# A change to a kernel

A Trainium2 kernel in Tile for eight cores. Each change is traced through the code before it is run; then its result is given, and at the end why.

## The reference

~~~python
import numpy as np
import jax
import jax.numpy as jnp
def _softmax(x, axis=-1):
    return jax.nn.softmax(x, axis=axis)
def _gelu(x):
    return jax.nn.gelu(x, approximate=True)
def _silu(x):
    return jax.nn.silu(x)
def _sigmoid(x):
    return jax.nn.sigmoid(x)
def _layernorm(x, axis=-1, eps=1e-05):
    m = jnp.mean(x, axis=axis, keepdims=True)
    v = jnp.var(x, axis=axis, keepdims=True)
    return (x - m) / jnp.sqrt(v + eps)
def _scatter_add(tgt, idx, src, axis=0):
    return tgt.at[idx].add(src)
def _segment_sum(src, seg, n):
    return jax.ops.segment_sum(src, seg, n)
kernel_name = 'mk_macaron_d1_jaxref_r8_d07b52'
def setup_float32(seed: int=0):
    np.random.seed(seed)
    _w = jnp.asarray
    def _L0_attn_setup():
        import jax, jax.numpy as jnp
        import numpy as np
        import math
        DIM = 128
        NUM_HEADS = 16
        BATCH = 2
        SEQ = 256
        def _get_attention_slopes(n):
            def pow2_slopes(n):
                start = 2 ** (-2 ** (-(math.log2(n) - 3)))
                return [start * start ** i for i in range(n)]
            if math.log2(n).is_integer():
                return pow2_slopes(n)
            c = 2 ** math.floor(math.log2(n))
            return pow2_slopes(c) + _get_attention_slopes(2 * c)[0::2][:n - c]
        key = jax.random.key(0)
        k1, k2, k3 = jax.random.split(key, 3)
        x = jax.random.normal(k1, (BATCH, SEQ, DIM), dtype=jnp.float32)
        w_qkv = jax.random.normal(k2, (DIM, 3 * DIM), dtype=jnp.float32) / np.sqrt(DIM)
        w_proj = jax.random.normal(k3, (DIM, DIM), dtype=jnp.float32) / np.sqrt(DIM)
        return {'x': x, 'w_qkv': w_qkv, 'w_proj': w_proj}
    _L0_attn_in = _L0_attn_setup()
    def _L0_ffn_setup():
        import jax, jax.numpy as jnp
        import numpy as np
        D_MODEL = 128
        HIDDEN = 256
        E_ROUTED = 14
        E_SHARED = 2
        TOP_K = 2
        EPS = 1e-09
        RMS_EPS = 1.1920929e-07
        def _ffn(xn, rw, W1, W2):
            ms = jnp.mean(xn * xn, axis=-1, keepdims=True)
            h = xn * jax.lax.rsqrt(ms + RMS_EPS) * rw
            return jax.nn.silu(h @ W1) @ W2
        key = jax.random.key(0)
        ks = jax.random.split(key, 9)
        B, T = (2, 128)
        x = jax.random.normal(ks[0], (B, T, D_MODEL), dtype=jnp.float32)
        router_w = jax.random.normal(ks[1], (D_MODEL, E_ROUTED), dtype=jnp.float32) * 0.006
        rms_w = jnp.ones((E_ROUTED, D_MODEL), dtype=jnp.float32)
        w1 = jax.random.normal(ks[2], (E_ROUTED, D_MODEL, HIDDEN), dtype=jnp.float32) * 0.02
        w2 = jax.random.normal(ks[3], (E_ROUTED, HIDDEN, D_MODEL), dtype=jnp.float32) * 0.02
        rms_w_s = jnp.ones((E_SHARED, D_MODEL), dtype=jnp.float32)
        w1_s = jax.random.normal(ks[4], (E_SHARED, D_MODEL, HIDDEN), dtype=jnp.float32) * 0.02
        w2_s = jax.random.normal(ks[5], (E_SHARED, HIDDEN, D_MODEL), dtype=jnp.float32) * 0.02
        return {'x': x, 'router_w': router_w, 'rms_w': rms_w, 'w1': w1, 'w2': w2, 'rms_w_s': rms_w_s, 'w1_s': w1_s, 'w2_s': w2_s}
    _L0_ffn_in = _L0_ffn_setup()
    _d = {'L0_attn_x': _L0_attn_in['x'], 'L0_attn_w_qkv': _L0_attn_in['w_qkv'], 'L0_attn_w_proj': _L0_attn_in['w_proj'], 'L0_ffn_router_w': _L0_ffn_in['router_w'], 'L0_ffn_rms_w': _L0_ffn_in['rms_w'], 'L0_ffn_w1': _L0_ffn_in['w1'], 'L0_ffn_w2': _L0_ffn_in['w2'], 'L0_ffn_rms_w_s': _L0_ffn_in['rms_w_s'], 'L0_ffn_w1_s': _L0_ffn_in['w1_s'], 'L0_ffn_w2_s': _L0_ffn_in['w2_s']}
    _x0 = _d['L0_attn_x']
    _d['L0_attn_x'] = jax.random.normal(jax.random.fold_in(jax.random.key(0), 1), (4, 1024, 128), dtype=_x0.dtype)
    del _x0
    return _d
def reference_float32(L0_attn_x, L0_attn_w_qkv, L0_attn_w_proj, L0_ffn_router_w, L0_ffn_rms_w, L0_ffn_w1, L0_ffn_w2, L0_ffn_rms_w_s, L0_ffn_w1_s, L0_ffn_w2_s):
    def _L0_attn_ref(x, w_qkv, w_proj):
        import jax, jax.numpy as jnp
        import numpy as np
        import math
        DIM = 128
        NUM_HEADS = 16
        BATCH = 2
        SEQ = 256
        def _get_attention_slopes(n):
            def pow2_slopes(n):
                start = 2 ** (-2 ** (-(math.log2(n) - 3)))
                return [start * start ** i for i in range(n)]
            if math.log2(n).is_integer():
                return pow2_slopes(n)
            c = 2 ** math.floor(math.log2(n))
            return pow2_slopes(c) + _get_attention_slopes(2 * c)[0::2][:n - c]
        B, N, D = x.shape
        H = NUM_HEADS
        Dh = D // H
        qkv = x @ w_qkv
        q, k, v = jnp.split(qkv, 3, axis=-1)
        split_heads = lambda t: t.reshape(B, N, H, Dh).transpose(0, 2, 1, 3)
        q, k, v = (split_heads(q), split_heads(k), split_heads(v))
        scale = Dh ** (-0.5)
        att = jnp.einsum('bhnd,bhmd->bhnm', q, k) * scale
        slopes = jnp.asarray(_get_attention_slopes(H), dtype=att.dtype)
        pos_bias = slopes[None, :, None, None] * jnp.arange(N, dtype=att.dtype)[None, None, None, :]
        att = att + pos_bias
        big_neg = jnp.finfo(att.dtype).min
        causal = jnp.tril(jnp.ones((N, N), dtype=bool))[None, None]
        att = jnp.where(causal, att, big_neg)
        att = jax.nn.softmax(att, axis=-1)
        out = jnp.einsum('bhnm,bhmd->bhnd', att, v)
        out = out.transpose(0, 2, 1, 3).reshape(B, N, D)
        return out @ w_proj
    def _L0_ffn_ref(x, router_w, rms_w, w1, w2, rms_w_s, w1_s, w2_s):
        import jax, jax.numpy as jnp
        import numpy as np
        D_MODEL = 128
        HIDDEN = 256
        E_ROUTED = 14
        E_SHARED = 2
        TOP_K = 2
        EPS = 1e-09
        RMS_EPS = 1.1920929e-07
        def _ffn(xn, rw, W1, W2):
            ms = jnp.mean(xn * xn, axis=-1, keepdims=True)
            h = xn * jax.lax.rsqrt(ms + RMS_EPS) * rw
            return jax.nn.silu(h @ W1) @ W2
        B, T, D = x.shape
        N = B * T
        xf = x.reshape(N, D)
        gates = jax.nn.softmax(xf @ router_w, axis=-1)
        top_v, top_i = jax.lax.top_k(gates, TOP_K)
        masked = jnp.zeros_like(gates).at[jnp.arange(N)[:, None], top_i].set(top_v)
        masked = masked / (masked.sum(axis=-1, keepdims=True) + EPS)
        routed = jax.vmap(lambda rw_, W1_, W2_: _ffn(xf, rw_, W1_, W2_))(rms_w, w1, w2)
        routed_out = jnp.einsum('end,ne->nd', routed, masked)
        shared = jax.vmap(lambda rw_, W1_, W2_: _ffn(xf, rw_, W1_, W2_))(rms_w_s, w1_s, w2_s).sum(0)
        return (routed_out + shared).reshape(B, T, D)
    x = L0_attn_x
    x = x + 0.5 * _L0_ffn_ref(_layernorm(x, axis=-1), L0_ffn_router_w, L0_ffn_rms_w, L0_ffn_w1, L0_ffn_w2, L0_ffn_rms_w_s, L0_ffn_w1_s, L0_ffn_w2_s)
    x = x + _L0_attn_ref(_layernorm(x, axis=-1), L0_attn_w_qkv, L0_attn_w_proj)
    x = x + 0.5 * _L0_ffn_ref(_layernorm(x, axis=-1), L0_ffn_router_w, L0_ffn_rms_w, L0_ffn_w1, L0_ffn_w2, L0_ffn_rms_w_s, L0_ffn_w1_s, L0_ffn_w2_s)
    return x
_drawn_inputs = setup_float32
def setup_float32(seed=0):
    import zlib
    import numpy as np
    out = dict(_drawn_inputs(seed))
    spreads = {'L0_ffn_rms_w': (1.0, 0.6), 'L0_ffn_rms_w_s': (1.0, 0.6)}
    factors = {}
    for name, (base, spread) in spreads.items():
        noise = np.random.default_rng([zlib.crc32(name.encode()), seed]).standard_normal(out[name].shape)
        drawn = base * np.exp(spread * noise) if base else spread * noise
        out[name] = jnp.asarray(drawn.astype(out[name].dtype))
    for name, factor in factors.items():
        out[name] = (out[name] * factor).astype(out[name].dtype)
    return out
def setup_inputs():
    return {k: jnp.asarray(v).astype(jnp.bfloat16) for k, v in setup_float32(0).items()}
def reference(**inputs):
    out = reference_float32(**{k: v.astype(jnp.float32) for k, v in inputs.items()})
    return jax.tree.map(lambda v: v.astype(jnp.bfloat16), out)
~~~

## The kernel

This version passes the check below. Lines that stand in the diff are not repeated here, as marked.

~~~python
import math
import ml_dtypes
import numpy as np
import concourse.bass as bass
from concourse import mybir
from concourse.libnrt import PhysicalAddress, get_dma_mask_from_physical, logical_to_physical_core_id
F32 = mybir.dt.float32
BF16 = mybir.dt.bfloat16
U32 = mybir.dt.uint32
ACT = mybir.ActivationFunctionType
ALU = mybir.AluOpType
AX = mybir.AxisListType
EPS = 1e-5
RMS_EPS = 1.1920929e-07
GATE_EPS = 1e-9
NODE = 128
CHIP = 8
H, DH = 16, 8
SCALE = DH ** -0.5
def input_shard_spec():
    return {"L0_attn_x": (("core_a", "core_b"), None, None)}
def _bf(a):
    return np.asarray(a, np.float32).astype(ml_dtypes.bfloat16)
def _split3(v):
    v = np.asarray(v, np.float64)
    hi = _bf(v).astype(np.float64)
    mid = _bf(v - hi).astype(np.float64)
    lo = _bf(v - hi - mid).astype(np.float64)
    return hi, mid, lo
def _tables():
    slopes = np.array([2.0 ** (-0.5 * (i + 1)) for i in range(H)]) / SCALE
    hi, mid, lo = _split3(slopes)
    kc = np.zeros((2, 128, 8, 2, 64), np.float32)
    qc = np.zeros((2, 128, 512), np.float32)
    mk = np.zeros((2, 128, 64), np.float32)
    sc = np.zeros((128, 8), np.float32)
    u = np.arange(512)
    for par in range(2):
        tok_own = 2 * u + par
        tok_peer = 2 * u + 1 - par
        for r in range(4):
            for s, tok in enumerate((tok_own, tok_peer)):
                t2 = tok.reshape(8, 64)
                for j in range(3):
                    kc[par, 32 * r + 8 + j, :, s, :] = 8 * (t2 // 8)
                    kc[par, 32 * r + 11 + j, :, s, :] = t2 % 8
            for j in range(2):
                qc[par, 32 * r + 14 + j] = 128 * (u // 64) + 64
        w = np.arange(64)
        ktok = np.concatenate([2 * w + par, 2 * w + 1 - par])
        qtok = 2 * w + par
        mk[par] = (ktok[:, None] <= qtok[None, :])
    for g in range(4):
        for r in range(4):
            h = 4 * g + r
            for j in range(2):
                sc[32 * r + 8 + 3 * j, g] = hi[h]
                sc[32 * r + 9 + 3 * j, g] = mid[h]
                sc[32 * r + 10 + 3 * j, g] = lo[h]
                sc[32 * r + 14 + j, 4 + g] = -(hi, mid)[j][h]
    return kc.reshape(2, 128, 1024), qc, mk, sc
def kernel(tc, ins, outs):
    nc = tc.nc
    x_in = ins["L0_attn_x"]
    out = outs[0]
    kc_np, qc_np, mk_np, sc_np = _tables()
    kc_d = nc.inline_tensor(_bf(kc_np), name="kc_tab")
    qc_d = nc.inline_tensor(_bf(qc_np), name="qc_tab")
    mk_d = nc.inline_tensor(_bf(mk_np), name="mk_tab")
    sc_d = nc.inline_tensor(sc_np, name="sc_tab")
    idf_d = nc.inline_tensor(np.eye(128, dtype=np.float32), name="idf_tab")
    idb_d = nc.inline_tensor(_bf(np.eye(128)), name="idb_tab")
    misc_np = np.zeros((128, 24), np.float32)
# ... lines 74 to 80 stand in the diff
        tc.sbuf_pool(name="big", bufs=1) as bp,
        tc.sbuf_pool(name="work", bufs=2) as wp,
# ... lines 83 to 91 stand in the diff
        nc.sync.dma_start(xt[:], xv[bass.ds(par, 1)].squeeze(0))
        rms_b = cp.tile([16, 128], BF16, name="rms_b")
        nc.scalar.dma_start(rms_b[0:2, :], ins["L0_ffn_rms_w_s"][:])
        nc.scalar.dma_start(rms_b[2:16, :], ins["L0_ffn_rms_w"][:])
        idb = cp.tile([128, 128], BF16, name="idb")
        nc.scalar.dma_start(idb[:], idb_d[:])
        w1 = bp.tile([128, 16, 256], BF16, name="w1")
        w2 = bp.tile([128, 16, 2, 128], BF16, name="w2")
        nc.scalar.dma_start(w1[:, 0:2], ins["L0_ffn_w1_s"][:].rearrange("e d f -> d e f"))
        misc = cp.tile([128, 24], F32, name="misc")
        nc.scalar.dma_start(misc[:], misc_d[:])
        idf = cp.tile([128, 128], F32, name="idf")
        nc.scalar.dma_start(idf[:], idf_d[:])
        nc.sync.dma_start(w1[:, 2:6], ins["L0_ffn_w1"][0:4].rearrange("e d f -> d e f"))
        rw_b = cp.tile([128, 14], BF16, name="rw_b")
        nc.scalar.dma_start(rw_b[:], ins["L0_ffn_router_w"][:])
        nc.scalar.dma_start(w2[:, 0:2], ins["L0_ffn_w2_s"][:].rearrange("e (p c) d -> p e c d", c=2))
        for a, b in ((4, 10), (10, 14)):
            nc.sync.dma_start(w1[:, 2 + a:2 + b], ins["L0_ffn_w1"][a:b].rearrange("e d f -> d e f"))
        for a, b in ((0, 4), (4, 10), (10, 14)):
            nc.sync.dma_start(w2[:, 2 + a:2 + b], ins["L0_ffn_w2"][a:b].rearrange("e (p c) d -> p e c d", c=2))
        wqkv = bp.tile([128, 3, 4, 4, 8], BF16, name="wqkv")
        nc.sync.dma_start(wqkv[:], ins["L0_attn_w_qkv"][:].rearrange("d (t g r k) -> d t g r k", t=3, g=4, r=4))
        wpj = bp.tile([128, 128], BF16, name="wpj")
        nc.sync.dma_start(wpj[:], ins["L0_attn_w_proj"][:])
        kc = bp.tile([128, 2, 512], BF16, name="kc")
        nc.sync.dma_start(kc[:], kc_d[:].rearrange("two p (s n) -> two p s n", s=2)[bass.ds(par, 1)].squeeze(0))
        qc = bp.tile([128, 512], BF16, name="qc")
        nc.sync.dma_start(qc[:], qc_d[:][bass.ds(par, 1)].squeeze(0))
        mk = cp.tile([128, 64], BF16, name="mk")
        nc.sync.dma_start(mk[:], mk_d[:][bass.ds(par, 1)].squeeze(0))
        sc = cp.tile([128, 8], F32, name="sc")
        nc.sync.dma_start(sc[:], sc_d[:])
        warm = cp.tile([128, 512], BF16, name="warm")
        nc.vector.memset(warm[:], 0.0)
# ... lines 127 to 135 stand in the diff
        wqa = bp.tile([128, 2, 4, 4, 32], BF16, name="wqa")
        vaug = bp.tile([128, 8, 16, 32], BF16, name="vaug")
        hown = bp.tile([128, 2, 256], BF16, name="hown")
        hpeer = bp.tile([128, 2, 256], BF16, name="hpeer")
        kaug = [bp.tile([128, 2, 512], BF16, name="kaug%d" % g) for g in range(4)]
        qaug = [bp.tile([128, 512], BF16, name="qaug%d" % g) for g in range(4)]
# ... lines 142 to 294 stand in the diff
        def engines(src, dst, n, skip=0):
            free = get_dma_mask_from_physical(src, dst)
            got = [e for e in range(16) if free >> e & 1][skip:skip + n]
            assert len(got) == n, (src, dst, free)
            return sum(1 << e for e in got)
        def send_peer(cc, s):
            for arm in tc.SwitchCoreId([mybir.EngineType.Pool], n=NODE):
                me = arm.pa.phys
                base = arm.logical - arm.logical % CHIP
                peer = phys(base + ((arm.logical % CHIP) ^ 1))
                pa = PhysicalAddress.from_phys(peer)
                cc.remote_dma(
                    hpeer[:, s], hown[:, s], remote_sem=cc.sems[s], pid=pa.pnc, routing_id=pa.rid,
                    dma_engine_mask=engines(me, peer, 8),
                )
            cc.wait_inc(cc.sems[s], 8, acquire=[hpeer[:, s]])
        def send_root(cc, s, fin):
            for arm in tc.SwitchCoreId([mybir.EngineType.Pool], n=NODE):
                me = arm.pa.phys
                rank = arm.logical % CHIP
                root = phys(arm.logical - rank)
                pa = PhysicalAddress.from_phys(root)
                for t in range(2):
                    cc.remote_dma(
                        obuf[:, 2 * s + t, rank // 2, rank % 2], fin[:, t], remote_sem=cc.sems[2 + s], pid=pa.pnc, routing_id=pa.rid,
                        dma_engine_mask=engines(me, root, 4, 4 * t),
                    )
                if rank == 0:
                    cc.wait_inc(cc.sems[2 + s], 64, acquire=[obuf[:, 2 * s:2 * s + 2]])
        def ho(s):
            return hown[:, s].rearrange("p (a n) -> p a n", a=4)
        def hp(s):
            return hpeer[:, s].rearrange("p (a n) -> p a n", a=4)
        def do_q(s, g):
            qp = pm.tile([128, 256], F32, name="qp", tag="m")
            nc.tensor.matmul(qp[:], wqa[:, 0, g].rearrange("d r k -> d (r k)"), hown[:, s], start=True, stop=True)
            nc.vector.scalar_tensor_tensor(qaug[g][:, 256 * s:256 * s + 256], qp[:], sc[:, g:g + 1], qc[:, 256 * s:256 * s + 256], ALU.add, ALU.add)
        def do_k(s, g):
            kp = pm.tile([128, 4, 2, 64], F32, name="kp", tag="m")
            wk = wqa[:, 1, g].rearrange("d r k -> d (r k)")
            nc.tensor.matmul(kp[:, :, 0], wk, ho(s), start=True, stop=True)
            nc.tensor.matmul(kp[:, :, 1], wk, hp(s), start=True, stop=True)
            nc.vector.scalar_tensor_tensor(kaug[g][:, s], kp[:].rearrange("p a b n -> p (a b n)"), sc[:, 4 + g:5 + g], kc[:, s], ALU.add, ALU.add)
        def do_v(s):
            wv = wqkv[:, 2].rearrange("d g r k -> d (g r k)")
            vp = pm.tile([128, 4, 16, 8], F32, name="vp", tag="m")
            for i, hx in enumerate((ho(s), hp(s))):
                for b in range(4):
                    nc.tensor.matmul(vp[64 * i:64 * i + 64, b].rearrange("p h k -> p (h k)"), hx[:, b], wv, start=True, stop=True, tile_position=(0, 64 * i))
            nc.vector.tensor_copy(vaug[:, 4 * s:4 * s + 4, :, 0:8].rearrange("p b h k -> p (b h) k"), vp[:].rearrange("p b h k -> p (b h) k"))
        def g_qk(s, gs, first_v=False):
            for n, g in enumerate(gs):
                if not (s and g < 0):
                    do_k(s, g)
                yield
                if first_v and n == 0:
                    do_v(s)
                    yield
        def g_q(s, gs):
            for g in gs:
                do_q(s, g)
                yield
        def s_units(s, gs):
            b = 4 * s
            units = []
            for g in gs:
                for rp in range(2):
                    if s:
                        units.append((rp, 512, [(g, 0, 0, 256, 0), (g, 1, 0, 256, 256)], False))
                        units.append((rp, 512, [(g, 2, 0, 256, 0), (g, 3, 0, 256, 256)], False))
                    units.append((rp, 512, [
                        (g, b, 0, 256, 192), (g, b + 3, 192, 64, 0), (g, b + 2, 128, 64, 64), (g, b + 1, 64, 64, 128),
                        (g, b + 2, 192, 64, 448)], True))
            for rp in range(2):
                units.append((rp, 256, [(gs[0], b + 1, 128, 128, 0), (gs[1], b + 1, 128, 128, 128)], False))
            return units
        def attention(hooks):
            units = []
            for s in range(2):
                for gs in ((0, 1), (2, 3)):
                    us = s_units(s, gs)
                    for n, u in enumerate(us):
                        units.append((s, gs, n, len(us), u))
            accs = {}
            done = {}
            seen = set()
# ... lines 381 to 405 stand in the diff
                    for j in range(2):
                        r = 2 * rp + j
                        ks = kaug[g][32 * r:32 * r + 16, kb // 4, 128 * (kb % 4):128 * (kb % 4) + 128]
                        nc.tensor.matmul(
                            S[:, j, o:o + w], ks, qaug[g][32 * r:32 * r + 16, 256 * s + q0:256 * s + q0 + w],
                            start=True, stop=True, tile_position=(32 * r, 0),
                        )
                P = pp_.tile([128, 2, 512], BF16, name="P")
                nc.scalar.activation(P[:, :, 0:wid], S[:, :, 0:wid], ACT.Exp, scale=SCALE)
                if masked:
# ... lines 416 to 444 stand in the diff
            pp = pm.tile([128, 2, 128], F32, name="pp", tag="m")
            for t in range(2):
                nc.tensor.matmul(pp[:, t], oT[:, t], wpj[:], start=True, stop=True)
            nc.vector.tensor_tensor(x2[:, 2 * s:2 * s + 2], pp[:], x1[:, 2 * s:2 * s + 2], ALU.add)
            yield
        def chain(*gens):
            for g in gens:
                yield from g
        nc.gpsimd.memset(obuf[:], 0.0)
        ov = out[:].rearrange("b (t p q) d -> p t b (q d)", t=4, q=2)
        ENG = {mybir.EngineType.Activation, mybir.EngineType.PE, mybir.EngineType.DVE}
# ... lines 456 to 586 stand in the diff
                    else:
                        lag = min(n - 6, 5)
                    while len(held) > lag:
                        flush(held.pop(0))
                    if n < 8:
                        next(f, None)
                while held:
                    flush(held.pop(0))
            for s in range(2):
                send_root(cc, s, fin[s])
                for t in range(2 * s, 2 * s + 2):
                    nc.sync.dma_start(ov[:, t], obuf[:, t].rearrange("p b q d -> p b (q d)"))
~~~

## The check

Each version is built for the chip and then run in the instruction-level simulator with its race detector on. The run must end, and the outputs must be finite and agree with the reference within bounds. A version can fail by a data race, a semaphore race, a deadlock, NaN or inf, wrong values, a read of memory that it has not written, or a refusal by the build. The simulator fills memory that was never written with NaN and refuses most reads of bytes that still belong to an earlier tile. Tile gives a tile its slot at its first write; tiles of one tag take their slots in the order in which the code first writes them, while other ready work may be reordered; a deadlock over slots is found when the kernel is built. The race detector takes semaphore waits and drains, with what follows from them, as order. Queue order serves between TensorE's matmuls and transposes, except in the row-tile case below; on another engine it does not order a compute instruction's write after an earlier compute instruction's read, whatever the distance. It also counts as data races, when nothing orders them, two engines on one PSUM bank and 32-partition quadrant, reads included; two matmuls from different row tiles of one tiling mode into one bank and quadrant; and two Pool instructions in which different Q7 cores both read or both write the same 16 partitions, the cores being counted from each operand's start partition. A wait on an engine's compute instruction covers its earlier compute instructions. Most reads of SBUF or PSUM bytes last written under another tensor's name are refused, padding included.

## Change 1, to the kernel above

~~~diff
--- before.py
+++ after.py
@@ -74,7 +74,7 @@
     misc_np[:, 0:14] = np.arange(14)[None, :]
     misc_np[:, 16:20] = -0.5
     misc_d = nc.inline_tensor(misc_np, name="misc_tab")
-    gd = [nc.dram_tensor("gates_dram%d" % s, [14, 256], BF16) for s in range(4)]
+    gd = [nc.dram_tensor("gates_dram%d" % s, [14, n], BF16) for s, n in enumerate((512, 256, 256))]
     par = nc.sync.partition_id() % 2
     with (
         tc.sbuf_pool(name="const", bufs=1) as cp,
@@ -83,9 +83,9 @@
         tc.sbuf_pool(name="abuf", bufs=14) as ap_,
         tc.sbuf_pool(name="gbuf", bufs=4) as gp_,
         tc.sbuf_pool(name="pbuf", bufs=6) as pp_,
-        tc.psum_pool(name="pz", bufs=2) as pz,
-        tc.psum_pool(name="pacc", bufs=2) as pacc,
-        tc.psum_pool(name="pm", bufs=2) as pm,
+        tc.psum_pool(name="pz", bufs=3) as pz,
+        tc.psum_pool(name="pacc", bufs=1) as pacc,
+        tc.psum_pool(name="pm", bufs=1) as pm,
     ):
         xt = bp.tile([128, 4, 128], BF16, name="xt")
         xv = x_in[0].rearrange("(t p two) d -> two p t d", two=2, p=128)
@@ -127,9 +127,10 @@
         tl = cp.tile([128, 8], F32, name="tl")
         nc.vector.memset(tl[:], 0.0)
         nc.scalar.activation(tl[:], tl[:], ACT.Silu)
-        for _ in range(14):
-            wz = pz.tile([128, 512], F32, name="wz", tag="z")
-            nc.tensor.matmul(wz[:], warm[:, 0:128], warm[:], start=True, stop=True)
+        def warmup(n):
+            for _ in range(n):
+                wz = pz.tile([128, 512], F32, name="wz", tag="z")
+                nc.tensor.matmul(wz[:], warm[:, 0:128], warm[:], start=True, stop=True)
         rw32 = cp.tile([128, 14], F32, name="rw32")
         rmsT = cp.tile([128, 16], F32, name="rmsT")
         w1s = bp.tile([128, 16, 256], BF16, name="w1s")
@@ -142,153 +143,138 @@
         x1 = bp.tile([128, 4, 128], F32, name="x1")
         x2 = bp.tile([128, 4, 128], F32, name="x2")
         obuf = bp.tile([128, 4, 4, 2, 128], BF16, name="obuf")
-        neg = misc[:, 16:18]
         def prep_w1(e, eng):
             eng.tensor_scalar(w1s[:, e], w1[:, e], rmsT[:, e:e + 1], None, ALU.mult)
-        def ln_stats(src, s):
-            mv = wp.tile([128, 2, 2], F32, name="mv")
-            st = wp.tile([128, 2, 6], F32, name="st")
-            for t in range(2):
-                nc.vector.bn_stats(st[:, t], src[:, 2 * s + t])
-            for t in range(2):
+        def ln_stats(src, n):
+            mv = wp.tile([128, n, 2], F32, name="mv%d" % n)
+            st = wp.tile([128, n, 6], F32, name="st%d" % n)
+            for t in range(n):
+                nc.vector.bn_stats(st[:, t], src[:, t])
+            for t in range(n):
                 nc.vector.bn_aggr(mv[:, t], st[:, t])
             return mv
         class Pre:
             pass
-        def g_norm(p, src, s):
-            mv = ln_stats(src, s)
-            ab = wp.tile([128, 2, 2], F32, name="ab")
+        def g_norm(p, src, n, h32_eng):
+            mv = ln_stats(src, n)
+            ab = wp.tile([128, 2, n], F32, name="ab%d" % n)
             nc.vector.tensor_scalar(ab[:, 1], mv[:, :, 1], 1.0 + RMS_EPS, RMS_EPS * EPS, ALU.mult, ALU.add)
-            pw = wp.tile([128, 2, 2], F32, name="pw")
-            nc.gpsimd.tensor_tensor(pw[:, 1], ab[:, 1], neg, ALU.pow)
+            pw = wp.tile([128, 2, n], F32, name="pw%d" % n)
+            nc.gpsimd.tensor_tensor(pw[:, 1], ab[:, 1], misc[:, 16:16 + n], ALU.pow)
             nc.vector.tensor_scalar(ab[:, 0], mv[:, :, 1], EPS, None, ALU.add)
-            nc.gpsimd.tensor_tensor(pw[:, 0], ab[:, 0], neg, ALU.pow)
-            yield
-            xs = wp.tile([128, 2, 128], F32, name="xs")
-            tp = pm.tile([128, 2, 128], F32, name="tp", tag="m")
-            for t in range(2):
-                nc.vector.tensor_scalar(xs[:, t], src[:, 2 * s + t], mv[:, t, 0:1], pw[:, 1, t:t + 1], ALU.subtract, ALU.mult)
+            nc.gpsimd.tensor_tensor(pw[:, 0], ab[:, 0], misc[:, 16:16 + n], ALU.pow)
+            yield
+            xs = wp.tile([128, n, 128], F32, name="xs%d" % n)
+            tp = pm.tile([128, n, 128], F32, name="tp%d" % n, tag="m")
+            for t in range(n):
+                nc.vector.tensor_scalar(xs[:, t], src[:, t], mv[:, t, 0:1], pw[:, 1, t:t + 1], ALU.subtract, ALU.mult)
                 nc.tensor.transpose(tp[:, t], xs[:, t], idf[:])
-            yield
-            p.h16 = wp.tile([128, 256], BF16, name="h16")
-            nc.vector.tensor_copy(p.h16[:], tp[:])
-            yield
-            p.h32 = wp.tile([128, 256], F32, name="h32")
-            nc.vector.tensor_copy(p.h32[:], tp[:])
-            p.ir = wp.tile([128, 2], F32, name="ir")
+            h16 = wp.tile([128, 128 * n], BF16, name="h16_%d" % n)
+            p.h16 = [h16[:, 256 * i:256 * i + 256] for i in range(n // 2)]
+            tpf = tp[:].rearrange("p t n -> p (t n)")
+            for i in range(n // 2):
+                nc.vector.tensor_copy(p.h16[i], tpf[:, 256 * i:256 * i + 256])
+            p.h32 = wp.tile([128, 128 * n], F32, name="h32_%d" % n)
+            if h32_eng is nc.scalar:
+                nc.scalar.activation(p.h32[:], tpf, ACT.Copy)
+            else:
+                nc.vector.tensor_copy(p.h32[:], tpf)
+            p.ir = wp.tile([128, n], F32, name="ir%d" % n)
             nc.vector.tensor_tensor(p.ir[:], pw[:, 0], ab[:, 1], ALU.mult)
             nc.vector.tensor_tensor(p.ir[:], p.ir[:], pw[:, 1], ALU.mult)
-        def g_gates(p, dram):
-            lp = pm.tile([128, 2, 14], F32, name="lp", tag="m")
-            for t in range(2):
+        def g_gates(p, n, dram):
+            W = lambda shape, dt, name: wp.tile(shape, dt, name="%s_%d" % (name, n))
+            lp = pm.tile([128, n, 14], F32, name="lp%d" % n, tag="m")
+            for t in range(n):
                 nc.tensor.matmul(lp[:, t], p.h32[:, 128 * t:128 * t + 128], rw32[:], start=True, stop=True)
-            lg = wp.tile([128, 2, 14], F32, name="lg")
-            nc.vector.tensor_tensor(lg[:], lp[:], p.ir[:].unsqueeze(2).to_broadcast([128, 2, 14]), ALU.mult)
-            m8 = wp.tile([128, 2, 8], F32, name="m8")
-            i8 = wp.tile([128, 2, 8], U32, name="i8")
-            for t in range(2):
+            lg = W([128, n, 14], F32, "lg")
+            nc.vector.tensor_tensor(lg[:], lp[:], p.ir[:].unsqueeze(2).to_broadcast([128, n, 14]), ALU.mult)
+            m8 = W([128, n, 8], F32, "m8")
+            i8 = W([128, n, 8], U32, "i8")
+            for t in range(n):
                 nc.vector.max(m8[:, t], lg[:, t])
-            ee = wp.tile([128, 2, 2, 14], F32, name="ee")
-            d = wp.tile([128, 2, 14], F32, name="d")
-            nc.vector.tensor_tensor(d[:], lg[:], m8[:, :, 0:1].to_broadcast([128, 2, 14]), ALU.subtract)
-            for t in range(2):
+            ee = W([128, n, 2, 14], F32, "ee")
+            d = W([128, n, 14], F32, "d")
+            nc.vector.tensor_tensor(d[:], lg[:], m8[:, :, 0:1].to_broadcast([128, n, 14]), ALU.subtract)
+            for t in range(n):
                 nc.vector.max_index(i8[:, t], m8[:, t], lg[:, t])
-            idx = wp.tile([128, 2, 2], F32, name="idx")
+            yield
+            th = W([128, n, 14], F32, "th")
+            nc.scalar.activation(th[:], d[:], ACT.Tanh, scale=0.5)
+            idx = W([128, n, 2], F32, "idx")
             nc.vector.tensor_copy(idx[:], i8[:, :, 0:2])
-            io = misc[:, 0:14].unsqueeze(1).to_broadcast([128, 2, 14])
-            o1 = wp.tile([128, 2, 14], F32, name="o1")
-            o2 = wp.tile([128, 2, 14], F32, name="o2")
-            nc.vector.tensor_tensor(o1[:], io, idx[:, :, 0:1].to_broadcast([128, 2, 14]), ALU.is_equal)
-            nc.vector.tensor_tensor(o2[:], io, idx[:, :, 1:2].to_broadcast([128, 2, 14]), ALU.is_equal)
+            io = misc[:, 0:14].unsqueeze(1).to_broadcast([128, n, 14])
+            o1 = W([128, n, 14], F32, "o1")
+            o2 = W([128, n, 14], F32, "o2")
+            nc.vector.tensor_tensor(o1[:], io, idx[:, :, 0:1].to_broadcast([128, n, 14]), ALU.is_equal)
+            nc.vector.tensor_tensor(o2[:], io, idx[:, :, 1:2].to_broadcast([128, n, 14]), ALU.is_equal)
+            yield
+            nc.vector.tensor_scalar(th[:], th[:], -1.0, 1.0, ALU.mult, ALU.add)
             nc.vector.tensor_tensor(o1[:], o1[:], o2[:], ALU.add)
-            yield
-            th = wp.tile([128, 2, 14], F32, name="th")
-            nc.scalar.activation(th[:], d[:], ACT.Tanh, scale=0.5)
-            yield
-            nc.vector.tensor_scalar(th[:], th[:], -1.0, 1.0, ALU.mult, ALU.add)
-            rc = wp.tile([128, 2, 14], F32, name="rc")
+            rc = W([128, n, 14], F32, "rc")
             nc.vector.reciprocal(rc[:], th[:])
-            nc.vector.tensor_scalar(ee[:, 0], rc[:], 2.0, -1.0, ALU.mult, ALU.add)
-            nc.vector.tensor_tensor(ee[:, 1], ee[:, 0], o1[:], ALU.mult)
-            sm = wp.tile([128, 2, 2], F32, name="sm")
+            nc.vector.tensor_scalar(ee[:, :, 0], rc[:], 2.0, -1.0, ALU.mult, ALU.add)
+            nc.vector.tensor_tensor(ee[:, :, 1], ee[:, :, 0], o1[:], ALU.mult)
+            sm = W([128, n, 2], F32, "sm")
             nc.vector.tensor_reduce(sm[:], ee[:], AX.X, ALU.add)
-            dn = wp.tile([128, 2], F32, name="dn")
-            nc.vector.scalar_tensor_tensor(dn[:], sm[:, 0], GATE_EPS, sm[:, 1], ALU.mult, ALU.add)
+            dn = W([128, n], F32, "dn")
+            nc.vector.scalar_tensor_tensor(dn[:], sm[:, :, 0], GATE_EPS, sm[:, :, 1], ALU.mult, ALU.add)
             nc.vector.reciprocal(dn[:], dn[:])
-            if dram is None:
-                nc.vector.tensor_scalar(dn[:], dn[:], 0.5, None, ALU.mult)
-            p.gt = wp.tile([128, 2, 14], F32, name="gt")
-            nc.vector.tensor_tensor(p.gt[:], ee[:, 1], dn[:].unsqueeze(2).to_broadcast([128, 2, 14]), ALU.mult)
-            if dram is None:
-                return
-            gp = pm.tile([14, 2, 128], F32, name="gp", tag="m")
-            for t in range(2):
-                nc.tensor.transpose(gp[:, t], p.gt[:, t], idf[:])
-            yield
-            gT = wp.tile([14, 256], BF16, name="gT")
+            gt = W([128, n, 14], F32, "gt")
+            nc.vector.tensor_tensor(gt[:], ee[:, :, 1], dn[:].unsqueeze(2).to_broadcast([128, n, 14]), ALU.mult)
+            gp = pm.tile([14, n, 128], F32, name="gp%d" % n, tag="m")
+            for t in range(n):
+                nc.tensor.transpose(gp[:, t], gt[:, t], idf[:])
+            gT = W([14, 128 * n], BF16, "gT")
             nc.vector.tensor_copy(gT[:], gp[:])
             nc.sync.dma_start(dram[:], gT[:])
-            p.G = wp.tile([128, 14, 256], BF16, name="G")
-            nc.sync.dma_start(p.G[:, 0:6], dram[0:6].partition_broadcast(128))
-            nc.sync.dma_start(p.G[:, 6:14], dram[6:14].partition_broadcast(128))
+            G = W([128, n // 2, 14, 256], BF16, "G")
+            for i in range(n // 2):
+                nc.sync.dma_start(G[:, i, 0:6], dram[0:6, 256 * i:256 * i + 256].partition_broadcast(128))
+                nc.sync.dma_start(G[:, i, 6:14], dram[6:14, 256 * i:256 * i + 256].partition_broadcast(128))
+            p.G = [G[:, i] for i in range(n // 2)]
         def run(*gens):
             for g in gens:
                 for _ in g:
                     pass
         def new_y():
-            return pacc.tile([128, 2, 128], F32, name="y", tag="acc")
-        def u_z(k, p):
+            return pacc.tile([128, 2, 2, 128], F32, name="y", tag="acc")
+        def u_z(k, h16):
             z = pz.tile([128, 2, 2, 256], F32, name="z", tag="z")
             for e in range(2):
                 for c in range(2):
-                    nc.tensor.matmul(z[:, e, c], w1s[:, 2 * k + e, c::2], p.h16[:], start=True, stop=True)
+                    nc.tensor.matmul(z[:, e, c], w1s[:, 2 * k + e, c::2], h16, start=True, stop=True)
             a = ap_.tile([128, 2, 2, 256], BF16, name="a")
             nc.scalar.activation(a[:], z[:], ACT.Silu)
             return a
-        def u_gate(k, p, a):
+        def u_gate(k, G, a, eng):
             if k == 0:
                 return a
             a2 = gp_.tile([128, 2, 2, 256], BF16, name="a2")
-            gv = p.G[:, 2 * k - 2:2 * k].unsqueeze(2).to_broadcast([128, 2, 2, 256])
-            nc.vector.tensor_tensor(a2[:], a[:], gv, ALU.mult)
+            gv = G[:, 2 * k - 2:2 * k].unsqueeze(2).to_broadcast([128, 2, 2, 256])
+            eng.tensor_tensor(a2[:], a[:], gv, ALU.mult)
             return a2
-        def u_y(k, a, y):
+        def u_y(k, a, y, first):
             for t in range(2):
                 for e in range(2):
                     for c in range(2):
                         nc.tensor.matmul(
                             y[:, t], a[:, e, c, 128 * t:128 * t + 128], w2[:, 2 * k + e, c],
-                            start=(k == 0 and t == 0 and e == 0 and c == 0), stop=(k == 7 and e == 1 and c == 1),
+                            start=(first and t == 0 and e == 0 and c == 0), stop=(k == 7 and e == 1 and c == 1),
                             skip_group_check=True,
                         )
-        def u_post(k, a, p, dst):
-            ye = pacc.tile([128, 2, 2, 128], F32, name="ye", tag="acc")
-            for t in range(2):
-                for e in range(2):
-                    for c in range(2):
-                        nc.tensor.matmul(
-                            ye[:, t, e], a[:, e, c, 128 * t:128 * t + 128], w2[:, 2 * k + e, c],
-                            start=(t == 0 and e == 0 and c == 0), stop=(c == 1), skip_group_check=True,
-                        )
-            return ye
-        def u_acc(k, ye, p, dst):
-            for t in range(2):
-                for e in range(2):
-                    g = 2 * k - 2 + e
-                    nc.vector.scalar_tensor_tensor(dst[:, t], ye[:, t, e], p.gt[:, t, g:g + 1], dst[:, t], ALU.mult, ALU.add)
         def g_attn_h(s):
-            mv = ln_stats(x1, s)
+            mv = ln_stats(x1[:, 2 * s:2 * s + 2], 2)
             va = wp.tile([128, 2], F32, name="va")
             nc.vector.tensor_scalar(va[:], mv[:, :, 1], EPS, None, ALU.add)
             rs = wp.tile([128, 2], F32, name="rs")
-            nc.gpsimd.tensor_tensor(rs[:], va[:], neg, ALU.pow)
+            nc.gpsimd.tensor_tensor(rs[:], va[:], misc[:, 16:18], ALU.pow)
             yield
             hn = wp.tile([128, 2, 128], BF16, name="hn")
             tp = pm.tile([128, 256], BF16, name="tpb", tag="m")
             for t in range(2):
                 nc.vector.tensor_scalar(hn[:, t], x1[:, 2 * s + t], mv[:, t, 0:1], rs[:, t:t + 1], ALU.subtract, ALU.mult)
                 nc.tensor.transpose(tp[:, 128 * t:128 * t + 128], hn[:, t], idb[:])
-            yield
             nc.vector.tensor_copy(hown[:, s], tp[:])
         def phys(logical):
             return logical_to_physical_core_id(logical, 0, trn_type="TRN2")
@@ -381,25 +367,25 @@
             pend = []
             def pv(item):
                 s, gs, n, tot, (rp, wid, pieces, masked), P = item
-                for g in gs:
-                    if (s, g) not in accs:
-                        accs[(s, g)] = pacc.tile([128, 256], F32, name="acc", tag="acc")
+                if (s, gs[0]) not in accs:
+                    pair = pacc.tile([128, 2, 256], F32, name="acc", tag="acc")
+                    for n2, g in enumerate(gs):
+                        accs[(s, g)] = pair[:, n2]
                 for g, kb, q0, w, o in pieces:
                     for i in range(2):
                         r = 2 * rp + i
                         nc.tensor.matmul(
                             accs[(s, g)][32 * r:32 * r + 32, q0:q0 + w], vaug[:, kb, 4 * g + r], P[:, i, o:o + w],
-                            start=(s, g, r) not in seen, stop=(n >= tot - 2),
+                            start=(s, gs, r) not in seen, stop=(n >= tot - 2),
                             tile_position=(0, 32 * r), skip_group_check=True,
                         )
-                        seen.add((s, g, r))
+                        seen.add((s, gs, r))
                 if n == tot - 1:
                     for g in gs:
                         ab = wp.tile([128, 256], BF16, name="accs%d" % g)
-                        nc.vector.tensor_copy(ab[:], accs[(s, g)][:])
+                        nc.vector.tensor_copy(ab[:], accs[(s, g)])
                         done[(s, g)] = ab
             for i, (s, gs, n, tot, u) in enumerate(units):
-                hooks(i, done)
                 rp, wid, pieces, masked = u
                 S = pz.tile([128, 2, 512], F32, name="S", tag="z")
                 for g, kb, q0, w, o in pieces:
@@ -416,29 +402,26 @@
                     v = P[:, :, 0:256].rearrange("p i (a n) -> p i a n", a=4)
                     nc.vector.tensor_tensor(v, v, mk[:].unsqueeze(1).unsqueeze(1).to_broadcast([128, 2, 4, 64]), ALU.mult)
                 pend.append((s, gs, n, tot, u, P))
-                if len(pend) > 2:
+                hooks(i, done)
+                if len(pend) > 3:
                     pv(pend.pop(0))
             while pend:
                 pv(pend.pop(0))
             return done
         def g_out(s, done):
-            tps = []
+            tp = pm.tile([128, 2, 16, 32], BF16, name="otp", tag="m")
             for t in range(2):
-                tp = pm.tile([128, 16, 32], BF16, name="otp", tag="m")
                 for g in range(4):
-                    nc.tensor.transpose(tp[:, 4 * g:4 * g + 4].rearrange("p r k -> p (r k)"), done[(s, g)][:, 128 * t:128 * t + 128], idb[:])
-                tps.append(tp)
-            os_ = []
-            for t in range(2):
-                rec = wp.tile([128, 16, 1], F32, name="rec")
-                nc.vector.reciprocal(rec[:], tps[t][:, :, 8:9])
-                o_ = wp.tile([128, 16, 8], BF16, name="o_")
-                nc.vector.tensor_tensor(o_[:], tps[t][:, :, 0:8], rec[:].to_broadcast([128, 16, 8]), ALU.mult)
-                os_.append(o_)
+                    nc.tensor.transpose(tp[:, t, 4 * g:4 * g + 4].rearrange("p r k -> p (r k)"), done[(s, g)][:, 128 * t:128 * t + 128], idb[:])
+            rec = wp.tile([128, 2, 16, 1], F32, name="rec")
+            nc.vector.reciprocal(rec[:], tp[:, :, :, 8:9])
+            o_ = wp.tile([128, 2, 16, 8], BF16, name="o_")
+            nc.vector.tensor_tensor(o_[:], tp[:, :, :, 0:8], rec[:].to_broadcast([128, 2, 16, 8]), ALU.mult)
+            os_ = [o_[:, 0], o_[:, 1]]
             yield
             tq = pm.tile([128, 2, 128], BF16, name="tq", tag="m")
             for t in range(2):
-                nc.tensor.transpose(tq[:, t], os_[t][:].rearrange("p h k -> p (h k)"), idb[:])
+                nc.tensor.transpose(tq[:, t], os_[t].rearrange("p h k -> p (h k)"), idb[:])
             oT = wp.tile([128, 2, 128], BF16, name="oT")
             nc.vector.tensor_copy(oT[:], tq[:])
             yield
@@ -456,131 +439,106 @@
         with tc.collective(
             replica_groups=[list(range(8))], shared_outs=[hpeer[:], obuf[:]], sems=4,
         ) as cc:
-            PA, PB = Pre(), Pre()
+            p = Pre()
             with tc.manual_schedule(engines=ENG):
+                warmup(8)
                 rmp = pm.tile([128, 16], BF16, name="rmp", tag="m")
                 nc.tensor.transpose(rmp[:], rms_b[:], idb[0:16, 0:16])
+                warmup(5)
                 nc.vector.tensor_copy(rmsT[:], rmp[:])
-                nA, nB = g_norm(PA, xt, 0), g_norm(PB, xt, 1)
-                next(nA)
-                prep_w1(0, nc.vector)
-                prep_w1(1, nc.vector)
-                next(nB)
-                next(nA)
-                next(nA)
+                for e in range(4):
+                    nc.scalar.activation(w1s[:, e], w1[:, e], ACT.Copy, scale=rmsT[:, e:e + 1])
+                nn = g_norm(p, xt, 4, nc.scalar)
+                next(nn)
+                run(nn)
                 a = {}
-                a[0] = u_z(0, PA)
-                run(nA)
-                prep_w1(2, nc.vector)
-                prep_w1(3, nc.vector)
+                seq = [(s, k) for s in range(2) for k in range(8)]
+                def z_next():
+                    s, k = seq[len(a)]
+                    a[(s, k)] = u_z(k, p.h16[s])
+                z_next()
                 nc.vector.tensor_copy(rw32[:], rw_b[:])
-                a[1] = u_z(1, PA)
-                gA = g_gates(PA, None)
-                next(gA)
-                next(nB)
-                prep_w1(4, nc.vector)
-                prep_w1(5, nc.vector)
-                a[2] = u_z(2, PA)
-                next(gA)
-                next(nB)
-                run(nB)
-                prep_w1(6, nc.vector)
-                prep_w1(7, nc.vector)
+                gg = g_gates(p, 4, gd[0])
+                next(gg)
+                z_next()
+                for e in range(4, 8):
+                    prep_w1(e, nc.vector)
                 for e in range(8, 16):
                     prep_w1(e, nc.gpsimd)
-                y = new_y()
-                u_y(0, a[0], y)
-                a[3] = u_z(3, PA)
-                run(gA)
-                nc.vector.scalar_tensor_tensor(x1[:, 0:2], y[:], 0.5, xt[:, 0:2], ALU.mult, ALU.add)
-                ye = {1: u_post(1, a[1], PA, None)}
-                u_acc(1, ye[1], PA, x1[:, 0:2])
-                a[4] = u_z(4, PA)
-                gB = g_gates(PB, gd[1])
-                next(gB)
-                ye[2] = u_post(2, a[2], PA, None)
-                u_acc(2, ye[2], PA, x1[:, 0:2])
-                a[5] = u_z(5, PA)
-                next(gB)
-                ye[3] = u_post(3, a[3], PA, None)
-                a[6] = u_z(6, PA)
-                next(gB)
-                u_acc(3, ye[3], PA, x1[:, 0:2])
-                run(gB)
-                ye[4] = u_post(4, a[4], PA, None)
-                u_acc(4, ye[4], PA, x1[:, 0:2])
-                a[7] = u_z(7, PA)
-                b = {}
-                for k in (5, 6, 7):
-                    ye[k] = u_post(k, a[k], PA, None)
-                    u_acc(k, ye[k], PA, x1[:, 0:2])
-                    b[k - 5] = u_z(k - 5, PB)
+                next(gg)
+                z_next()
+                run(gg)
+                y = [None, None]
+                def y_one(s, k):
+                    if k == 0:
+                        y[s] = yy[:, s]
+                    eng = nc.vector
+                    u_y(k, u_gate(k, None if k == 0 else p.G[s], a[(s, k)], eng), y[s], (s, k) == (0, 0))
+                yy = new_y()
+                z_next()
+                y_one(0, 0)
+                while len(a) < 10:
+                    z_next()
+                y_one(1, 0)
+                for k in range(1, 8):
+                    y_one(0, k)
+                    if len(a) < 16:
+                        z_next()
                 nc.gpsimd.memset(wqa[:], 0.0)
                 for t in range(2):
                     nc.gpsimd.tensor_copy(wqa[:, t, :, :, 0:8], wqkv[:, t])
                 hA = g_attn_h(0)
+                nc.vector.scalar_tensor_tensor(x1[:, 0:2], y[0], 0.5, xt[:, 0:2], ALU.mult, ALU.add)
+                y_one(1, 1)
                 next(hA)
-                y = new_y()
-                u_y(0, b[0], y)
-                b[3] = u_z(3, PB)
-                next(hA)
+                y_one(1, 2)
                 run(hA)
-                b[4] = u_z(4, PB)
+                y_one(1, 3)
             send_peer(cc, 0)
             with tc.manual_schedule(engines=ENG):
                 nc.gpsimd.memset(vaug[:], 1.0)
-                for k in range(1, 4):
-                    u_y(k, u_gate(k, PB, b[k]), y)
-                    if k + 4 < 8:
-                        b[k + 4] = u_z(k + 4, PB)
-                    do_q(0, k - 1)
-                do_q(0, 3)
+                for k in range(4, 8):
+                    y_one(1, k)
+                    do_q(0, k - 4)
+                nc.vector.scalar_tensor_tensor(x1[:, 2:4], y[1], 0.5, xt[:, 2:4], ALU.mult, ALU.add)
+                hB = g_attn_h(1)
+                next(hB)
                 do_k(0, 0)
-                u_y(4, u_gate(4, PB, b[4]), y)
+                run(hB)
                 do_v(0)
-                u_y(5, u_gate(5, PB, b[5]), y)
                 do_k(0, 1)
-                for k in range(6, 8):
-                    u_y(k, u_gate(k, PB, b[k]), y)
-                nc.vector.scalar_tensor_tensor(x1[:, 2:4], y[:], 0.5, xt[:, 2:4], ALU.mult, ALU.add)
-                run(g_attn_h(1))
             send_peer(cc, 1)
             with tc.manual_schedule(engines=ENG):
                 p0, p1 = Pre(), Pre()
-                todo = {}
                 state = {}
                 def hooks(i, done):
-                    if i == 1:
-                        do_k(0, 2)
-                    elif i == 2:
-                        do_k(0, 3)
-                    elif 5 <= i < 9:
-                        do_q(1, i - 5)
-                    elif i == 9:
+                    if i < 2:
+                        do_k(0, 2 + i)
+                    elif 3 <= i < 7:
+                        do_q(1, i - 3)
+                    elif i == 8:
                         do_v(1)
-                    elif 10 <= i < 14:
-                        do_k(1, i - 10)
-                    elif i == 15:
-                        state["f"] = chain(g_out(0, done), g_norm(p0, x2, 0), iter([None]), g_gates(p0, gd[2]))
+                    elif 9 <= i < 13:
+                        do_k(1, i - 9)
+                    elif i == 16:
+                        state["f"] = chain(g_out(0, done), g_norm(p0, x2[:, 0:2], 2, nc.vector), iter([None]), g_gates(p0, 2, gd[1]))
                     if "f" in state:
                         next(state["f"], None)
                 done = attention(hooks)
                 run(state["f"])
-                f = chain(g_out(1, done), g_norm(p1, x2, 1), g_gates(p1, gd[3]))
+                f = chain(g_out(1, done), g_norm(p1, x2[:, 2:4], 2, nc.vector), g_gates(p1, 2, gd[2]))
                 fin = [wp.tile([128, 2, 128], BF16, name="fin") for _ in range(2)]
-                seq = [(0, k) for k in range(8)] + [(1, k) for k in range(8)]
-                ys = [None, None]
+                y2 = new_y()
                 P2 = (p0, p1)
                 held = []
                 def flush(item):
-                    s, k, a = item
-                    if ys[s] is None:
-                        ys[s] = new_y()
-                    u_y(k, u_gate(k, P2[s], a), ys[s])
+                    s, k, a_ = item
+                    G = None if k == 0 else P2[s].G[0]
+                    u_y(k, u_gate(k, G, a_, nc.vector), y2[:, s], (s, k) == (0, 0))
                     if k == 7:
-                        nc.vector.scalar_tensor_tensor(fin[s][:], ys[s][:], 0.5, x2[:, 2 * s:2 * s + 2], ALU.mult, ALU.add)
+                        nc.vector.scalar_tensor_tensor(fin[s][:], y2[:, s], 0.5, x2[:, 2 * s:2 * s + 2], ALU.mult, ALU.add)
                 for n, (s, k) in enumerate(seq):
-                    held.append((s, k, u_z(k, P2[s])))
+                    held.append((s, k, u_z(k, P2[s].h16[0])))
                     next(f, None)
                     if n < 8:
                         lag = 2
~~~

### Trace

1. The diff in order.
   - `gd`: three DRAM tensors, [14,512], [14,256], [14,256], instead of four.
   - PSUM pools: `pz` 3, `pacc` 1, `pm` 1, formerly 2 each.
   - The 14 warm-up matmuls become `warmup(n)`, called as 8 and 5.
   - `neg` goes; `ln_stats`, `g_norm` and `g_gates` take `n` (4 or 2), with tile names ending in `n`. `h32` may be copied by ScalarE. `ee` is now [128,n,2,14].
   - `new_y` becomes [128,2,2,128]; `u_post` and `u_acc` go; `u_y` gets `first`.
   - Attention: two heads groups share one `pair` tile; `start` is keyed on `(s, gs, r)`; `hooks` runs after the append; lag 3.
   - `g_out`: one `otp` tile for both t. The driver is rewritten throughout.

2. PSUM space. `z` is 2·2·256·4 = 4096 B, and `S` is the same, so `pz` takes 3·4096 = 12288 B. `y` and `pair` are 2048 B in one slot. The largest `m` tiles are `tp4` (4·128·4), `gp4`, `kp`, `vp` and `otp` (2·16·32·2), all at most 2048 B. The total is 16384 B, exactly eight banks. No matmul output crosses a bank: `z[:, e, c]` is 1 KiB inside one.

3. SBUF space, since `G_4` is 14336 B in each of two slots. `bp` sums to 66560, `cp` to about 2496, `abuf` 28672, `gbuf` 8192, `pbuf` 12288: 118208. One `wp` slot set is 23072 for n=4, 11776 for n=2 and 4288 for the rest; twice that is 78272. The total is 196480 B against about 212992 usable. It fits with some 16 KiB over.

4. Can one `m` slot deadlock? That needs an `m` tile whose last read is coded after the next `m` tile's first write. `rmp`: read by `nc.vector.tensor_copy(rmsT[:], rmp[:])`; only `z` tiles lie between. `tp4`: transposes, two `h16` copies and the `h32` copy lie in one generator segment. `lp4` is read by `lg` before any yield. `gp4` is read by `gT` in its segment. `tpb` is now written and copied with no yield between. In block 2 `next(hB)` touches no PSUM, then `do_k(0, 0)`, then `run(hB)`. In hooks, `do_k`/`do_q`/`do_v` end at i = 12 and the chain begins at 16, so they never interleave; `otp`, `tq` and `pp` each finish within a segment. No cycle arises.

5. One `acc` slot: `yy`, four pairs, `y2`. `yy`'s last read is the `x1[:, 2:4]` update in block 2, before the first `pv`. Each pair's two copies are coded at `n == tot - 1`, before the next pair's first `pv`. The last pair is copied before `attention` returns; `y2` is first written in `flush`. Closed.

6. Accumulation in shared `yy`. Does a second start erase a half? `start=(first and t == 0 and e == 0 and c == 0)` with `first` true only for (0,0). `y_one(0, 0)` is the first PE write; it clears the bank's bits. `y_one(1, 0)` follows without start, and its columns 256..511 have clear bits, so they are overwritten, as the Trainium skill's PSUM page says of a write without `first_mm`. Later k add. `y2` follows the same order. The DVE read of `y[0]` falls between PE writes to `y[1]` in the same bank; Tile serialises any same-bank pair of engines within a tensor.

7. Accumulation in `pair`. Each r occupies quadrant r. For s=0, gs=(0,1): unit 0 (g=0, rp=0) starts r=0 and r=1 on a full 256-column piece; unit 1 starts r=2 and r=3. Units 2 and 3 (g=1) carry no start and find columns 256..511 clear, first piece again full width. Had the key stayed per g, g=1 would have cleared g=0's bits; it was changed with the tile. For s=1 the first piece is `(g, 0, 0, 256, 0)`, also full. All PV matmuls have row position 0, so no different row tiles share the bank.

8. Hook timing. s=0 gives 6 units per pair, s=1 gives 14; 40 in all. `do_k(0,2)` and `do_k(0,3)` run at i = 0 and 1, before unit 6 uses g=2. `do_q(1, ·)` at 3..6, before unit 12. Unit 14 first uses kb≥4 of g=0; `do_k(1,0)` ran at 9. `do_v(1)` at 8. At iteration i, item i−3 is popped after the hooks, so item 11 is done in iteration 14, and `g_out(0, done)` at 16 finds all four keys. The two groups for unit 0 rest on `do_k(0,0)`, `do_k(0,1)`, `do_v(0)` and `do_q(0, 0..3)` in block 2.

9. Block 1 order. `a` reaches 3 before `run(gg)`, 4 before `y_one(0, 0)`, then 10; (1,0) is index 8, present. For k=1..6 indices 10..15 follow. With 14 slots, index 14 can take the slot of (0,0), read at `y_one(0, 0)`; index 15 can take one freed since, such as that of (0,1), read at k=1. `P`: at most four pending of six. w1s: experts 0..3 from ScalarE before `u_z`; 4..7 on DVE and 8..15 on Pool before the third `z_next`. `rw32` is written before `lp4`. `p.G` is set by `run(gg)` before `y_one(0, 1)`.

10. `hA = g_attn_h(0)` stands before `x1[:, 0:2]` is written. Does it read stale bytes? It is a generator; its body begins at `next(hA)`, after the `scalar_tensor_tensor`. `hB` runs after the `x1[:, 2:4]` write. `hown[:, 0]` is complete at `run(hA)` before `send_peer(cc, 0)`, and `hown[:, 1]` before the second send. Semaphores are untouched.

11. Gate values. `misc_np[:, 16:20] = -0.5` covers `misc[:, 16:16 + n]` for n=4. `ee[:, :, 0]` and `ee[:, :, 1]` are [128,n,14]; the reduce over X gives [128,n,2]; `dn` is sm0·eps + sm1. The 0.5 formerly folded into `dn` is now in `y[0], 0.5, xt`. `gT` columns 256i..256i+255 are tokens of t = 2i and 2i+1, matching `p.h16[i]` and `G[:, i]`. `gd[0]`, `gd[1]`, `gd[2]` have the widths of their `n`.

12. New operands. `nc.scalar.activation(w1s[:, e], w1[:, e], ACT.Copy, scale=rmsT[:, e:e + 1])` takes an fp32 [128,1] scale; the Trainium skill's ScalarE page allows per-partition pointers. `p.h32` on ScalarE reads `tp4`'s bank while DVE reads it for `h16`: two engines on one bank, reads included. Is it ordered? Tile serialises any same-bank pair of two engines within a tensor, reads not excepted. `rec` and `o_` read bf16 PSUM, legal on VectorE. Pool's operands are all SBUF.

13. The tail. `f` needs about seven resumes; n=0..7 gives two each, so `P2[1].h16` exists at n=8 and its `G` before (1,1) is flushed. `fin` has two tiles in two slots.

14. Weighing: no fault is found. The riskiest accesses are the two halves sharing one accumulation bank, closed by `start=(s, gs, r) not in seen` and by the single `first`, and the ScalarE read of `tp4` beside DVE's, closed by Tile's bank serialisation. The forecast is a pass, with the remaining doubt on that read pair.

Verdict before the run: it passes the check (chance of passing: 83 in 100).

### Result

The version passed the check.

## Why change 1 passed

A near version produced NaN or inf:

~~~text
concourse.bass_interp.WorkerFailure: Worker process crashed during simulation: 1 (exit code 1), 5 (exit code 1), 6 (exit code 1), 7 (exit code 1), 8 (exit code 1)
Worker 1 raised bass_rust.NonfiniteError: rec_1274 has 1024 nonfinite elements, 3.125%
(The other workers' errors are in this exception's `raised`, and on stderr.)
~~~

From that version to this one:

~~~diff
--- before.py
+++ after.py
@@ -255,5 +255,5 @@
             eng.tensor_tensor(a2[:], a[:], gv, ALU.mult)
             return a2
-        def u_y(k, a, y):
+        def u_y(k, a, y, first):
             for t in range(2):
                 for e in range(2):
@@ -261,5 +261,5 @@
                         nc.tensor.matmul(
                             y[:, t], a[:, e, c, 128 * t:128 * t + 128], w2[:, 2 * k + e, c],
-                            start=(k == 0 and e == 0 and c == 0), stop=(k == 7 and e == 1 and c == 1),
+                            start=(first and t == 0 and e == 0 and c == 0), stop=(k == 7 and e == 1 and c == 1),
                             skip_group_check=True,
                         )
@@ -377,8 +377,8 @@
                         nc.tensor.matmul(
                             accs[(s, g)][32 * r:32 * r + 32, q0:q0 + w], vaug[:, kb, 4 * g + r], P[:, i, o:o + w],
-                            start=(s, g, r) not in seen, stop=(n >= tot - 2),
+                            start=(s, gs, r) not in seen, stop=(n >= tot - 2),
                             tile_position=(0, 32 * r), skip_group_check=True,
                         )
-                        seen.add((s, g, r))
+                        seen.add((s, gs, r))
                 if n == tot - 1:
                     for g in gs:
@@ -474,5 +474,5 @@
                         y[s] = yy[:, s]
                     eng = nc.vector
-                    u_y(k, u_gate(k, None if k == 0 else p.G[s], a[(s, k)], eng), y[s])
+                    u_y(k, u_gate(k, None if k == 0 else p.G[s], a[(s, k)], eng), y[s], (s, k) == (0, 0))
                 yy = new_y()
                 z_next()
@@ -535,5 +535,5 @@
                     s, k, a_ = item
                     G = None if k == 0 else P2[s].G[0]
-                    u_y(k, u_gate(k, G, a_, nc.vector), y2[:, s])
+                    u_y(k, u_gate(k, G, a_, nc.vector), y2[:, s], (s, k) == (0, 0))
                     if k == 7:
                         nc.vector.scalar_tensor_tensor(fin[s][:], y2[:, s], 0.5, x2[:, 2 * s:2 * s + 2], ALU.mult, ALU.add)
~~~

The riskiest spot is the shared PSUM bank: `pair` puts two head groups into one 2 KiB bank, and `y` puts two token halves there. By the Trainium skill's PSUM page, a starting matmul clears the written bits of the whole bank in its quadrants; a later write without start then overwrites instead of adding.

`start=(s, gs, r) not in seen` gives one start per quadrant and pair. The second group finds its columns' bits clear and overwrites, and the last units, `(gs[0], b + 1, 128, 128, 0)`, still add. In FFN, `first and t == 0 and e == 0 and c == 0` does the same for `yy` and `y2`.

The near version keyed on `(s, g, r)`, so `gs[1]` started again and cleared the bits of `gs[0]`, whose columns 128 to 255 were then overwritten. Its message names `rec`, the reciprocal of the attention denominators. `rec` holds 128 × 2 × 16 = 4096 elements on one core, so 1024 at 3.125% means a total of 32768, eight times that, as `rec[:].to_broadcast([128, 2, 16, 8])` reads each element eight times: 128 elements. The overwrite accounts for 128. It leaves columns 128 to 255 of `gs[0]` with key block `b + 1` alone. For s=0, columns 192 to 255 have their offset at 128·3 + 64 = 448 and those keys end at token 255, so the position term is at most -193 times the slope: about -136 for head 0 and -96 for head 1, against -68 for head 2. The exponentials of heads 0 and 1 then vanish in the BF16 `P`, their sums are zero, and the reciprocal is infinite: 64 queries × 2 heads = 128. This is worked out from the code; the message does not list the elements. The near `u_y` also restarted at t=1 and, in `yy`, at the second half before the first was finished, which by the page's rule loses k=0 partial sums; no run shows that separately.

On a chip. No chip run of this version is shown, and a pass in the simulator leaves that open.

The trace in hindsight. The forecast was right. Step 7 decided it: it worked out that a per-`g` key would have had g=1 clear g=0's bits, which is the near version's attention edit; step 6 did the same for `yy` and `y2`. No step's conclusion proves false here. Step 6 is loose in saying that `y2` follows the same order: `flush` takes all eight k of the first half before the second half begins, while in `yy` `y_one(1, 0)` comes second; the single start covers both. The recounted sums hold: 16384 B of PSUM, 66560 B for the `big` pool, 40 attention units, item 11 flushed in iteration 14. The doubt left in step 12, ScalarE and VectorE both reading the `tp4` bank, is settled for the simulator, which reported no collision.

To carry over. When a change packs two accumulation groups that are open at once into one PSUM bank, check that only the first matmul issued in each bank and quadrant carries `start`, and trace a late piece of the first group that arrives after the second group's first write.
